# A change to a kernel

A Trainium2 kernel in Tile for eight cores. Each change is traced through the code before it is run; then its result is given, and at the end why.

## The inputs

From the reference program:

~~~python
kernel_name = 'mk_xattn_ffn_d2_seqx_r4_87c2b9'
~~~

The reference program's inputs, by name, type and shape, before any split over the cores:

~~~text
x: bfloat16 [16, 128, 256]
ctx_1024: bfloat16 [16, 128, 256]
L0_xattn_w_q: bfloat16 [256, 256]
L0_xattn_w_k: bfloat16 [256, 256]
L0_xattn_w_v: bfloat16 [256, 256]
L0_ffn_w12: bfloat16 [8, 1024, 256]
L0_ffn_w3: bfloat16 [8, 256, 512]
L0_ffn_gate_w: bfloat16 [8, 256]
L1_xattn_Wk: bfloat16 [16, 16]
L1_xattn_Wq: bfloat16 [16, 16]
L1_xattn_Wv: bfloat16 [16, 16]
L1_ffn_clip_x: bfloat16 [1]
L1_ffn_clip_down: bfloat16 [1]
L1_ffn_w_gate: bfloat16 [704, 256]
L1_ffn_w_up: bfloat16 [704, 256]
L1_ffn_w_down: bfloat16 [256, 704]
~~~

## The kernel

This version passes the check below. Parts that the changes do not touch are left out, as marked.

~~~python
import numpy as np
import ml_dtypes
from contextlib import ExitStack
from concourse import mybir
from concourse.libnrt import PhysicalAddress, logical_to_physical_core_id
from concourse.kernels.custom_comms.operand import get_peer_info
BF = mybir.dt.bfloat16
F32 = mybir.dt.float32
F16 = mybir.dt.float16
AF = mybir.ActivationFunctionType
OP = mybir.AluOpType
AX = mybir.AxisListType
ET = mybir.EngineType
GROUP = [list(range(8))]
ALL = ("core_a", "core_b", "hbm")
MAGIC = 1536.0
NT = [128] * 5 + [64]
C = 128
def input_shard_spec():
    return {
        "x": (ALL, None, None),
        "ctx_1024": (ALL, None, None),
        "L0_ffn_w12": (ALL, None, None),
        "L0_ffn_w3": (ALL, None, None),
        "L1_ffn_w_gate": (ALL, None),
        "L1_ffn_w_up": (ALL, None),
        "L1_ffn_w_down": (ALL, None),
    }
def chip_core(arm, r):
    n = arm.pa.node_id
    return PhysicalAddress.from_phys(logical_to_physical_core_id(arm.logical - arm.logical % 8 + r, n), node_id=n)
def kernel(tc, ins, outs):
    nc = tc.nc
    V, A, P, G, S = nc.vector, nc.scalar, nc.tensor, nc.gpsimd, nc.sync
# ... lines 35 to 39 left out
    i16[:16] = np.tile(np.eye(16, dtype=np.float32), (1, 8))
    iota = np.tile(np.arange(1, 129, dtype=np.float32), (128, 1))
# ... lines 42 to 50 left out
    with ExitStack() as es:
# ... lines 52 to 56 left out
        def t_(shape, dt, name):
            return sb.tile(shape, dt, name=name)
        def pst(shape, dt=F32):
            return ps.tile(shape, dt, name="mm", tag="mm")
        def yt(i, shape, dt=F32):
            return psy.tile(shape, dt, name=f"y{i}", tag=f"y{i}")
        xs = t_([128, 2, 256], BF, "xs")
        cx = t_([128, 2, 256], BF, "cx")
        CA = t_([128, 256], BF, "CA")
        CB = t_([128, 512], BF, "CB")
        CF = t_([128, 8], F32, "CF")
        S.dma_start(out=CA[:], in_=ca_d[:])
        A.preload_act_table_set("natural_log_exp_and_others")
        S.dma_start(out=xs[:], in_=ins["x"].rearrange("b s d -> s b d"))
        S.dma_start(out=cx[:], in_=ins["ctx_1024"].rearrange("b s d -> s b d"))
        w12 = t_([128, 8, 256], BF, "w12")
        w3 = t_([128, 2, 512], BF, "w3")
        wv_ = ins["L0_ffn_w12"][0].rearrange("(k c p) d -> p c k d", p=128, k=2)
        w12v = w12[:].rearrange("p (c k) d -> p c k d", k=2)
        w3v = ins["L0_ffn_w3"][0].rearrange("(a p) h -> p a h", p=128)
        wq = t_([128, 2, 256], BF, "wq")
        wk = t_([128, 2, 256], BF, "wk")
        wv = t_([128, 2, 256], BF, "wv")
        def ld(eng, w, n):
            eng.dma_start(out=w, in_=ins[n].rearrange("(a p) h -> p a h", p=128))
        ld(S, wq[:], "L0_xattn_w_q")
        S.dma_start(out=w12v[:, 0], in_=wv_[:, 0])
        S.dma_start(out=w3[:, :, 0:128], in_=w3v[:, :, 0:128])
        ld(S, wk[:], "L0_xattn_w_k")
        gw = t_([8, 256], BF, "gw")
        S.dma_start(out=gw[:], in_=ins["L0_ffn_gate_w"][:])
        ld(S, wv[:], "L0_xattn_w_v")
        S.dma_start(out=w12v[:, 1], in_=wv_[:, 1])
        S.dma_start(out=w3[:, :, 128:512], in_=w3v[:, :, 128:512])
        wS = t_([16, 3, 16], BF, "wS")
        for i, n in enumerate(("L1_xattn_Wk", "L1_xattn_Wq", "L1_xattn_Wv")):
            S.dma_start(out=wS[:, i, :], in_=ins[n][:])
        S.dma_start(out=CB[:], in_=cb_d[:])
        for c in range(2, 4):
            S.dma_start(out=w12v[:, c], in_=wv_[:, c])
        S.dma_start(out=CF[:], in_=cf_d[:])
        clip = t_([128, 2], BF, "clip")
        for i, n in enumerate(("L1_ffn_clip_x", "L1_ffn_clip_down")):
            S.dma_start(out=clip[:, i:i + 1], in_=ins[n][:].unsqueeze(0).to_broadcast([128, 1]))
        wgu = t_([88, 2, 256], BF, "wgu")
        for i, n in enumerate(("L1_ffn_w_gate", "L1_ffn_w_up")):
            S.dma_start(out=wgu[:, i, :], in_=ins[n][:])
        wdn = t_([32, 704], BF, "wdn")
        S.dma_start(out=wdn[:], in_=ins["L1_ffn_w_down"][:])
        identb, negm = CA[:, 0:128], CA[:, 128:256]
        i16f, iot, triu_b, bdm = [CB[:, i * 128:(i + 1) * 128] for i in range(4)]
        i16r = i16f[0:16]
        hmk = CF[:, 0:4]
        hom = CF[:, 4:8]
        wz = t_([128, 128], BF, "wz")
        V.memset(wz[:], 0.0)
        eps = t_([128, 1], F32, "eps")
        G.memset(eps[:], 1e-5)
        avg_b = t_([128, 128], BF, "avg_b")
        G.memset(avg_b[:], 1.0 / 256.0)
        ones_b = t_([128, 128], BF, "ones_b")
        G.memset(ones_b[:], 1.0)
        BDk = t_([128, 8, 32], BF, "BDk")
        G.memset(BDk[:], 0.0)
        V1 = t_([128, 2, 16, 17], BF, "V1")
# ... lines 122 to 130 left out
        GU = t_([128, 4, 768], BF, "GU")
# ... lines 132 to 135 left out
        identf = t_([128, 128], F32, "identf")
        hh = t_([128, 6, 256], F32, "hh")
        eo = [t_([128, 7, 256], BF, f"eo{b}") for b in range(2)]
        for b in range(2):
            G.memset(eo[b][:], 0.0)
        sgs = t_([128, 6, 256], F32, "sgs")
        ups = t_([128, 2, 256], F32, "ups")
        def ln_stats(src, nm):
            st = t_([128, 2, 6], F32, nm + "st")
            mv = t_([128, 2, 2], F32, nm + "mv")
            lv = t_([128, 2], F32, nm + "lv")
            rs = t_([128, 2], F32, nm + "rs")
            def stats(b):
                V.bn_stats(out=st[:, b, :], in_=src[:, b, :])
                V.bn_aggr(out=mv[:, b, :], in_=st[:, b, :])
            def rstd(b):
                A.activation(lv[:, b:b + 1], mv[:, b, 1:2], AF.Ln, bias=eps[:])
                A.activation(rs[:, b:b + 1], lv[:, b:b + 1], AF.Exp, scale=-0.5)
            return mv, rs, stats, rstd
        def ln_norm(src, dst, mv, rs, b, view=lambda a: a):
            V.tensor_scalar(dst, view(src[:, b, :]), mv[:, b, 0:1], rs[:, b:b + 1],
                            op0=OP.subtract, op1=OP.mult)
        def tr4(src, p, ident):
            for b in range(2):
                for a in range(2):
                    P.transpose(p[:, a, b * 128:(b + 1) * 128], src[:, b, a * 128:(a + 1) * 128], ident)
        wch = t_([128, 4, 768], BF, "wch")
        wps = {}
        def wtr(c):
            pa = yt(0, [128, 2, 2, 128], BF)
            for a in range(2):
                for k in range(2):
                    P.transpose(pa[:, a, k, :], w12v[:, c, k, a * 128:(a + 1) * 128], identb)
            pb = yt(2, [128, 2, 128], BF)
            for k in range(2):
                P.transpose(pb[:, k, :], w3[:, k, c * 128:(c + 1) * 128], identb)
            wps[c] = pa, pb
        def wev(c):
            pa, pb = wps[c]
            A.copy(wch[:, c, 0:512], pa[:].rearrange("p a k h -> p (a k h)"))
            A.copy(wch[:, c, 512:768], pb[:].rearrange("p k h -> p (k h)"))
        vcp = lambda o, i: V.tensor_copy(o, i)
        acp = lambda o, i: A.copy(o, i)
        wb = [None]
        def warm(n, bank=3):
            if wb[0] is None:
                wb[0] = yt(bank, [128, 512])
            for _ in range(n):
                P.matmul(wb[0][:], lhsT=wz[:], rhs=wz[:].unsqueeze(1).to_broadcast([128, 4, 128]), start=True, stop=True)
        def hilo(hi, lo, f):
            V.tensor_copy(hi, f)
            V.tensor_tensor(lo, f, hi, op=OP.subtract)
        W = [t_([128, 8, 768], BF, f"W{c}") for c in range(4)]
        QW = t_([128, 8, 544], BF, "QW")
        coll = tc.collective(replica_groups=GROUP, shared_outs=[w[:] for w in W] + [QW[:]], sems=5)
        cc = coll.__enter__()
        def share(c):
            cc.remote_dma_broadcast_einops(W[c][:], wch[:, c, :], remote_sem=cc.sems[c], repeat="R p f -> S p R f")
        xsT = t_([128, 2, 256], BF, "xsT")
        cxT = t_([128, 2, 256], BF, "cxT")
        kT = t_([128, 2, 256], BF, "kT")
        qT = t_([128, 2, 256], BF, "qT")
        v = t_([128, 2, 256], BF, "v")
        warm(5)
        wb[0] = None
        px = pst([128, 2, 256], BF)
        tr4(xs, px, identb)
        pc = pst([128, 2, 256], BF)
        tr4(cx, pc, identb)
        mv, rs, st1, rstd = ln_stats(xs, "l1")
        A.copy(cxT[:], pc[:])
        st1(0)
        V.tensor_copy(xsT[:], px[:])
        st1(1)
        pw = pst([128, 256])
        for a in range(2):
            P.matmul(pw[:], lhsT=avg_b[:], rhs=wq[:, a, :], start=a == 0, stop=a == 1)
        wqc = t_([128, 2, 256], BF, "wqc")
        V.tensor_tensor(wqc[:], wq[:], pw[:].unsqueeze(1).to_broadcast([128, 2, 256]), op=OP.subtract)
        wtr(0)
        wev(0)
        share(0)
        G.tensor_copy(wrep[:], wS[:].unsqueeze(2).to_broadcast([16, 3, 8, 16]))
        G.tensor_copy(iox[:], iot.unsqueeze(2).to_broadcast([128, C, 8]))
        G.tensor_copy(identf[:], identb)
        pk = pst([128, 2, 256])
        for m in range(2):
            for a in range(2):
                P.matmul(pk[:, m, :], lhsT=wk[:, a, m * 128:(m + 1) * 128], rhs=cxT[:, a, :],
                         start=a == 0, stop=a == 1)
        pq = pst([128, 2, 256])
        for m in range(2):
            for a in range(2):
                P.matmul(pq[:, m, :], lhsT=wqc[:, a, m * 128:(m + 1) * 128], rhs=xsT[:, a, :],
                         start=a == 0, stop=a == 1)
        V.tensor_copy(kT[:], pk[:])
        A.copy(qT[:], pq[:])
        rstd(0)
        rstd(1)
        rs16 = t_([128, 2], F32, "rs16")
        V.tensor_scalar(rs16[:], rs[:], 1.0 / 16.0, None, op0=OP.mult)
        gT = t_([128, 2, 8], BF, "gT")
        pgt = yt(3, [128, 2, 8], BF)
        for a in range(2):
            P.transpose(pgt[:, a, :], gw[:, a * 128:(a + 1) * 128], identb[0:8, 0:8])
        V.tensor_copy(gT[:], pgt[:])
        wvT = t_([128, 2, 256], BF, "wvT")
        pwt = pst([128, 2, 256], BF)
        for dc in range(2):
            for a in range(2):
                P.transpose(pwt[:, a, dc * 128:(dc + 1) * 128], wv[:, dc, a * 128:(a + 1) * 128], identb)
        pgm = yt(1, [128, 8])
        for a in range(2):
            P.matmul(pgm[:], lhsT=avg_b[:], rhs=gT[:, a, :], start=a == 0, stop=a == 1)
        sc = pst([128, 2, 128])
        for b in range(2):
            bs = slice(b * 128, (b + 1) * 128)
            P.matmul(sc[:, b, :], lhsT=identb, rhs=negm, start=True, stop=False)
            for a in range(2):
                P.matmul(sc[:, b, :], lhsT=qT[:, a, bs], rhs=kT[:, a, bs], start=False, stop=a == 1)
        V.tensor_copy(wvT[:], pwt[:])
        gcf = t_([128, 2, 8], F32, "gcf")
        ghl = t_([128, 2, 16], BF, "ghl")
        V.tensor_tensor(gcf[:], gT[:], pgm[:].unsqueeze(1).to_broadcast([128, 2, 8]), op=OP.subtract)
        nmx = t_([128, 2], F32, "nmx")
        nmr = t_([128, 2], F32, "nmr")
        V.tensor_reduce(out=nmx[:], in_=sc[:], axis=AX.X, op=OP.max, negate=True)
        V.tensor_copy(ghl[:, :, 0:8], gcf[:])
        V.tensor_tensor(nmr[:], nmx[:], rs16[:], op=OP.mult)
        V.tensor_tensor(ghl[:, :, 8:16], gcf[:], ghl[:, :, 0:8], op=OP.subtract)
        pr = t_([128, 2, 128], BF, "pr")
        ssum = t_([128, 2], F32, "ssum")
        for b in range(2):
            A.activation(pr[:, b, :], sc[:, b, :], AF.Exp, scale=rs16[:, b:b + 1], bias=nmr[:, b:b + 1],
                         accum_out=ssum[:, b:b + 1])
        pv = pst([128, 2, 256])
        for b in range(2):
            for a in range(2):
                P.matmul(pv[:, b, :], lhsT=cxT[:, a, b * 128:(b + 1) * 128], rhs=wv[:, a, :],
                         start=a == 0, stop=a == 1)
        pwg = yt(3, [128, 2, 8])
        for dc in range(2):
            for i, (hl, a) in enumerate(((0, 0), (0, 1), (1, 0), (1, 1))):
                P.matmul(pwg[:, dc, :], lhsT=wvT[:, a, dc * 128:(dc + 1) * 128], rhs=ghl[:, a, hl * 8:hl * 8 + 8],
                         start=i == 0, stop=i == 3)
        pgx = yt(1, [128, 2, 8])
        for b in range(2):
            for i, (hl, a) in enumerate(((0, 0), (0, 1), (1, 0), (1, 1))):
                P.matmul(pgx[:, b, :], lhsT=xsT[:, a, b * 128:(b + 1) * 128], rhs=ghl[:, a, hl * 8:hl * 8 + 8],
                         start=i == 0, stop=i == 3)
        wtr(1)
        wgl = t_([128, 2, 16], BF, "wgl")
        hilo(wgl[:, :, 0:8], wgl[:, :, 8:16], pwg[:])
# ... lines 289 to 291 left out
        rsum = t_([128, 2], F32, "rsum")
        V.reciprocal(rsum[:], ssum[:])
        pT = t_([128, 2, 128], BF, "pT")
        pp = pst([128, 2, 128], BF)
        for b in range(2):
            P.transpose(pp[:, b, :], pr[:, b, :], identb)
        pvg = yt(3, [128, 2, 8])
        for b in range(2):
            for i, (hl, a) in enumerate(((0, 0), (0, 1), (1, 0), (1, 1))):
# ... lines 301 to 304 left out
        hilo(vg[:, :, 0:8], vg[:, :, 8:16], pvg[:])
        wev(1)
        share(1)
        pga = yt(1, [128, 2, 8])
        for b in range(2):
            for i in range(2):
                P.matmul(pga[:, b, :], lhsT=pT[:, b, :], rhs=vg[:, b, i * 8:i * 8 + 8], start=i == 0, stop=i == 1)
        po = pst([128, 2, 256])
        for b in range(2):
            P.matmul(po[:, b, :], lhsT=pT[:, b, :], rhs=v[:, b, :], start=True, stop=True)
        wtr(2)
        wev(2)
        share(2)
        x1 = t_([128, 2, 256], F32, "x1")
        gsb = t_([128, 2, 8], F32, "gsb")
        m8 = t_([128, 2, 8], F32, "m8")
        sel = t_([128, 2, 8], BF, "sel")
        for b in range(2):
            V.scalar_tensor_tensor(gsb[:, b, :], pga[:, b, :], rsum[:, b:b + 1], xsg[:, b, :], op0=OP.mult, op1=OP.add)
        for b in range(2):
            V.max(out=m8[:, b, :], in_=gsb[:, b, :])
        V.tensor_tensor(sel[:], gsb[:], m8[:, :, 1:2].to_broadcast([128, 2, 8]), op=OP.is_ge)
        for b in range(2):
            V.scalar_tensor_tensor(x1[:, b, :], po[:, b, :], rsum[:, b:b + 1], xs[:, b, :],
                                   op0=OP.mult, op1=OP.add)
        rk = yt(3, [128, 2, 8])
        P.matmul(rk[:, 0, :], lhsT=triu_b, rhs=sel[:, 0, :], start=True, stop=True)
        P.matmul(rk[:, 1, :], lhsT=triu_b, rhs=sel[:, 1, :], start=True, stop=False)
        P.matmul(rk[:, 1, :], lhsT=ones_b[:], rhs=sel[:, 0, :], start=False, stop=True)
        warm(1, 1)
        wtr(3)
        warm(9, 1)
        wb[0] = None
        slot = t_([128, 2, 8], BF, "slot")
        mv, rs, st1, rstd = ln_stats(x1, "l2")
        st1(0)
        V.tensor_tensor(slot[:], rk[:], sel[:], op=OP.mult)
        st1(1)
        rstd(0)
        rstd(1)
        xn2 = t_([128, 2, 256], BF, "xn2")
        Pm = t_([128, 2, C, 8], BF, "Pm")
        def onehot(b):
            V.tensor_tensor(Pm[:, b], iox[:], slot[:, b, :].unsqueeze(1).to_broadcast([128, C, 8]), op=OP.is_equal)
        mrs = t_([128, 1], F32, "mrs")
        onehot(0)
        V.scalar_tensor_tensor(mrs[:], mv[:, 1, 0:1], -1.0, rs[:, 1:2], op0=OP.mult, op1=OP.mult)
        ln_norm(x1, xn2[:, 0, :], mv, rs, 0)
        onehot(1)
        A.activation(xn2[:, 1, :], x1[:, 1, :], AF.Identity, scale=rs[:, 1:2], bias=mrs[:])
        wev(3)
        share(3)
        A.preload_act_table_set("silu_and_others")
        BDv = t_([128, 128], BF, "BDv")
        KTp = t_([128, 4, 256], BF, "KTp")
        KM = t_([128, 4, 2, 4, 128], BF, "KM")
        def prep_bd():
            p = pst([128, 2, 128])
            r2 = lambda i: wrep[:, i].rearrange("p a b -> p (a b)")
            P.matmul(p[:, 0, :], lhsT=r2(0), rhs=r2(1), start=True, stop=True)
            P.matmul(p[:, 1, :], lhsT=r2(2), rhs=i16r, start=True, stop=True)
            V.scalar_tensor_tensor(BDk[:, :, 0:16], p[:, 0, :].rearrange("p (h d) -> p h d", d=16), 0.25,
                                   bdm.rearrange("p (h d) -> p h d", d=16), op0=OP.mult, op1=OP.mult)
            V.tensor_tensor(BDv[:], p[:, 1, :], bdm, op=OP.mult)
        def prep_kt(a):
            p = pst([128, 2, 256])
            for s in range(2):
                P.matmul(p[:, s, :], lhsT=BDk[:, 4 * s:4 * s + 4, :].rearrange("p a b -> p (a b)"), rhs=cxT[:, a, :],
                         start=True, stop=True)
            A.copy(KTp[:, 2 * a:2 * a + 2, :], p[:])
        def prep_km(j):
            for h in range(4):
                G.tensor_scalar(KM[:, j, :, h, :], KTp[:, j, :].rearrange("p (b k) -> p b k", b=2),
                                hmk[:, h:h + 1], hom[:, h:h + 1], op0=OP.mult, op1=OP.add)
        def prep_v():
            p = pst([128, 2, 256])
            for b in range(2):
                for a in range(2):
                    P.matmul(p[:, b, a * 128:(a + 1) * 128], lhsT=cxT[:, a, b * 128:(b + 1) * 128], rhs=BDv[:],
                             start=True, stop=True)
            A.copy(V1[:, :, :, 0:16], p[:].rearrange("p b (h d) -> p b h d", d=16))
        prep_bd()
        xg = t_([128, 2, 8, C], BF, "xg")
        def dispatch(g, a):
            p = pst([128, 4, C])
            for b in range(2):
                P.matmul(p[:], lhsT=xn2[:, b, a * 128:(a + 1) * 128],
                         rhs=Pm[:, b, :, g * 4:g * 4 + 4].rearrange("p c e -> p e c"), start=b == 0, stop=b == 1)
            (acp if a == 0 else vcp)(xg[:, a, g * 4:g * 4 + 4, :], p[:])
        dps = [pst([128, 4, C]) for _ in range(4)]
        for b in range(2):
            for i in range(4):
                g, a = divmod(i, 2)
                P.matmul(dps[i][:], lhsT=xn2[:, b, a * 128:(a + 1) * 128],
                         rhs=Pm[:, b, :, g * 4:g * 4 + 4].rearrange("p c e -> p e c"), start=b == 0, stop=b == 1)
        z = t_([128, 2], F32, "z")
# ... lines 401 to 403 left out
        wg = t_([128, 2, 8], BF, "wg")
        def gates1():
            V.tensor_tensor(z[:], m8[:, :, 0], m8[:, :, 1], op=OP.subtract)
            V.tensor_tensor(z[:], z[:], rs[:], op=OP.mult)
            A.activation(th[:], z[:], AF.Tanh, scale=0.5)
        def gates2(b):
            if b == 0:
                V.tensor_scalar(p2[:], th[:], -0.5, 0.5, op0=OP.mult, op1=OP.add)
            V.tensor_scalar(wa[:, b, :], gsb[:, b, :], m8[:, b, 0:1], th[:, b:b + 1], op0=OP.is_ge, op1=OP.mult)
            V.scalar_tensor_tensor(wg[:, b, :], wa[:, b, :], p2[:, b:b + 1], sel[:, b, :], op0=OP.add, op1=OP.mult)
        gates1()
        for i in range(4):
            g, a = divmod(i, 2)
            (acp if a == 0 else vcp)(xg[:, a, g * 4:g * 4 + 4, :], dps[i][:])
        PmT = t_([128, 2, 8, 128], BF, "PmT")
        Pw = t_([128, 2, C, 8], BF, "Pw")
        def weigh(b):
            G.tensor_tensor(Pw[:, b], Pm[:, b], wg[:, b, :].unsqueeze(1).to_broadcast([128, C, 8]), op=OP.mult)
        def pmt(b, g):
            p = pst([128, 4, 128], BF)
            for e in range(4):
                P.transpose(p[:, e, :], Pw[:, b, :, g * 4 + e], identb)
            A.copy(PmT[:, b, g * 4:g * 4 + 4], p[:])
        flag = t_([1, 1], mybir.dt.int32, "flag")
        cmx = t_([1, 1], F32, "cmx")
# ... lines 429 to 433 left out
        def bound1():
            V.tensor_copy(selb[:], hmk)
            V.tensor_tensor(sq[:], KTp[:], KTp[:], op=OP.mult)
        def bound2():
            p = pst([128, 8, 4])
            for i in range(8):
                j, b = divmod(i, 2)
                P.matmul(p[:, i, :], lhsT=sq[:, j, b * 128:(b + 1) * 128], rhs=selb[:], start=True, stop=True)
            V.tensor_reduce(out=nmx4[:], in_=p[:], axis=AX.XY, op=OP.max)
        def bound3():
            p = pst([1, 136])
            P.matmul(p[:, 0:128], lhsT=nmx4[:], rhs=identf[:], start=True, stop=True)
            for b in range(2):
                P.matmul(p[:, 128:136], lhsT=ones_b[:, 0:1], rhs=sel[:, b, :], start=b == 0, stop=b == 1)
            V.tensor_reduce(out=nm1[:], in_=p[:, 0:128], axis=AX.X, op=OP.max)
            V.tensor_reduce(out=cmx[:], in_=p[:, 128:136], axis=AX.X, op=OP.max)
            V.tensor_scalar(f1[:], cmx[:], C + 0.5, None, op0=OP.is_gt)
            V.scalar_tensor_tensor(flag[:], nm1[:], 24.0, f1[:], op0=OP.is_gt, op1=OP.add)
# ... lines 452 to 461 left out
        def q_amax(i):
            V.tensor_reduce(out=qam[:, i:i + 1], in_=wgu[:, i, :], axis=AX.X, op=OP.max, apply_absolute_value=True)
        def d_amax(i):
            V.tensor_reduce(out=dam[:, i:i + 1], in_=wdn[:, i * 352:(i + 1) * 352], axis=AX.X, op=OP.max,
                            apply_absolute_value=True)
        def q_scale():
            V.tensor_scalar(qsc[:], qam[:], 1.0 / 127.0, None, op0=OP.mult)
            V.reciprocal(qiv[:], qsc[:])
        def d_scale():
            V.tensor_tensor(dsc[:], dam[:, 0:1], dam[:, 1:2], op=OP.max)
            V.tensor_scalar(dsc[:], dsc[:], 1.0 / 127.0, None, op0=OP.mult)
            V.reciprocal(div[:], dsc[:])
        def q_up(i):
            A.activation(qu[:, i, :], wgu[:, i, :], AF.Identity, scale=qiv[:, i:i + 1], bias=mg[0:88])
        def d_up():
            V.tensor_scalar(du[:], wdn[:], div[:], MAGIC, op0=OP.mult, op1=OP.add)
        def q_down(i):
            V.tensor_scalar(qq[:, i, :], qu[:, i, :], MAGIC, qsc[:, i:i + 1], op0=OP.subtract, op1=OP.mult)
        def d_down():
            d3 = du[:].rearrange("p (r i) -> p r i", r=8)
            V.tensor_scalar(dq[:, 0:640].rearrange("p (j r i) -> p r j i", j=5, r=8),
                            d3[:, :, 0:80].rearrange("p r (j i) -> p r j i", j=5), MAGIC, dsc[:],
                            op0=OP.subtract, op1=OP.mult)
            V.tensor_scalar(dq[:, 640:704].rearrange("p (r i) -> p r i", r=8), d3[:, :, 80:88], MAGIC, dsc[:],
                            op0=OP.subtract, op1=OP.mult)
        def q_tr():
            p = pst([128, 4, 88], BF)
            for i in range(2):
                for a in range(2):
                    P.transpose(p[:, i * 2 + a, :], qq[:, i, a * 128:(a + 1) * 128], identb[0:88, 0:88])
            A.copy(qsh[:, 0:352], p[:].rearrange("p a i -> p (a i)"))
        def d_tr():
            p = pst([128, 6, 32], BF)
            for j in range(6):
                P.transpose(p[0:NT[j], j, :], dq[:, 128 * j:128 * j + NT[j]], identb[0:32, 0:32])
            A.copy(qsh[:, 352:512], p[:, 0:5, :].rearrange("p a i -> p (a i)"))
            A.copy(qsh[0:64, 512:544], p[0:64, 5, :])
        scl = t_([128, 2], F32, "scl")
        idscl = t_([128, 2, 128], F32, "idscl")
        def prep_scl():
            A.activation(scl[:], clip[:], AF.Tanh, scale=0.5)
            V.tensor_scalar(scl[:], scl[:], 0.5 / 127.0, 0.5 / 127.0, op0=OP.mult, op1=OP.add)
            for i in range(2):
                V.tensor_scalar(idscl[:, i, :], identf[:], scl[:, i:i + 1], None, op0=OP.mult)
        def many(*fs):
            def f():
                for g in fs:
                    g()
            return f
        L = lambda f, *a: (lambda: f(*a))
        fill = [
            many(L(gates2, 0), L(weigh, 0), L(prep_kt, 0)), many(L(gates2, 1), L(weigh, 1), L(prep_kt, 1)),
            many(prep_v, L(q_amax, 0)), many(L(q_amax, 1), q_scale), many(L(q_up, 0), L(d_amax, 0)),
            many(L(q_up, 1), L(d_amax, 1)), many(d_scale, L(pmt, 0, 0)), many(L(q_down, 0), L(pmt, 0, 1)),
            many(L(q_down, 1), L(pmt, 1, 0)), many(d_up, L(pmt, 1, 1)), many(q_tr, d_down), many(d_tr, bound1),
            many(prep_scl, bound2), bound3,
        ]
        y = [yt(i, [128, 2, 256]) for i in range(4)]
        steps = [(c, ep) for c in range(4) for ep in range(4)]
        hds = {}
        for c in range(4):
            cc.wait_inc(cc.sems[c], 16, acquire=[W[c][:]])
        def front(i):
            c, ep = steps[i]
            hp = pst([128, 2, 2, C])
            for e in range(2):
                for k in range(2):
                    for a in range(2):
                        o = a * 256 + k * 128
                        P.matmul(hp[:, e, k, :], lhsT=W[c][:, 2 * ep + e, o:o + 128], rhs=xg[:, a, 2 * ep + e, :],
                                 start=a == 0, stop=a == 1)
            sl = wkp.tile([128, 2, C], BF, name="sl")
            A.activation(sl[:], hp[:, :, 0, :], AF.Silu)
            hd = wkp.tile([128, 2, C], BF, name="hd")
            V.tensor_tensor(hd[:], sl[:], hp[:, :, 1, :], op=OP.mult)
            hds[i] = hd
        ysb = t_([128, 8, 256], BF, "ysb")
        def back(i):
            c, ep = steps[i]
            for e in range(2):
                P.matmul(y[ep][:, e, :], lhsT=hds[i][:, e, :], rhs=W[c][:, 2 * ep + e, 512:768],
                         start=(c == 0 and e == 0), stop=(c == 3 and e == 1), skip_group_check=True)
            if c == 3:
                for e in range(2):
                    (acp if e == 0 else vcp)(ysb[:, 2 * ep + e, :], y[ep][:, e, :])
        for i in range(16):
            front(i)
            if i >= 2:
                back(i - 2)
            if i < len(fill):
                fill[i]()
            if i in (1, 2):
                prep_km(2 * i - 2)
                prep_km(2 * i - 1)
            if i == 12:
                cc.remote_dma_broadcast_einops(QW[:], qsh[:], remote_sem=cc.sems[4], repeat="R p f -> S p R f")
                cc.wait_inc(cc.sems[4], 16, acquire=[QW[:]])
                coll.__exit__(None, None, None)
        for q in range(4):
            G.tensor_copy(GU[:, q, 0:640].rearrange("p (j r i) -> p r j i", j=5, r=8),
                          QW[:, :, q * 88:q * 88 + 80].rearrange("p r (j i) -> p r j i", j=5))
# ... lines 563 to 565 left out
        x2 = t_([128, 2, 256], F32, "x2")
        def mix(pm, e0, e1, bs=(0, 1)):
            for b in bs:
                for e in range(e0, e1):
                    P.matmul(pm[b][:], lhsT=PmT[:, b, e, :], rhs=ysb[:, e, :], start=e == 0, stop=e == 7)
        back(14)
        pm = [pst([128, 256]) for _ in range(2)]
        mix(pm, 0, 2)
        back(15)
        A.preload_act_table_set("natural_log_exp_and_others")
        mix(pm, 2, 8)
        mv3, rs3, stats3, rstd3 = ln_stats(x2, "l3")
        for b in range(2):
            V.tensor_tensor(x2[:, b, :], pm[b][:], x1[:, b, :], op=OP.add)
            stats3(b)
            rstd3(b)
        warm(6)
        def overflow():
            A.preload_act_table_set("silu_and_others")
            V.tensor_scalar(slot[:], slot[:], float(C), None, op0=OP.subtract)
            for b in range(2):
                V.tensor_tensor(Pm[:, b], iox[:], slot[:, b, :].unsqueeze(1).to_broadcast([128, C, 8]), op=OP.is_equal)
                weigh(b)
                for g in range(2):
                    pmt(b, g)
# ... lines 591 to 593 left out
            for e in range(8):
                yo = yt(e % 3, [128, 256])
                for c in range(4):
                    hp = pst([128, 2, C])
# ... lines 598 to 601 left out
                    sl = wkp.tile([128, 2, C], BF, name="sl")
                    hd = wkp.tile([128, 2, C], BF, name="hd")
# ... lines 604 to 615 left out
        PT = [t_([128, 16, 128], BF, f"PT{b}") for b in range(2)]
# ... lines 617 to 619 left out
        def trp(b, j0, j1, eng):
            p = pst([128, j1 - j0, 128], BF)
            for j in range(j0, j1):
                P.transpose(p[:, j - j0, :], xn3p[:, b, 4 * j:4 * j + 4, :].rearrange("p a b -> p (a b)"), identb)
            eng(xp3[b][:, j0:j1, :], p[:])
        def scores(b, j):
            p = yt(j, [128, 4, 128]) if b == 0 and j < 3 else pst([128, 4, 128])
            for h in range(4):
                P.matmul(p[:, h, :], lhsT=KM[:, j, b, h, :], rhs=xp3[b][:, j, :], start=True, stop=True)
            A.activation(PT[b][:, 4 * j:4 * j + 4, :], p[:], AF.Exp)
# ... lines 630 to 636 left out
        def ln4a(b):
            V.bn_aggr(out=mv4[:, b, :], in_=st4[:, b, 0:2 if b else 1])
            A.activation(lv4[:, b:b + 1], mv4[:, b, 1:2], AF.Ln, bias=eps[:])
            A.activation(rs4[:, b:b + 1], lv4[:, b:b + 1], AF.Exp, scale=-0.5)
        def ln4b(b):
            ln_norm(x3, xn4[:, b, :], mv4, rs4, b)
        def ln4c(b):
            V.tensor_reduce(out=m42[:, b:b + 1], in_=xn4[:, b, :], axis=AX.X, op=OP.max, apply_absolute_value=True)
# ... lines 645 to 649 left out
            def f1():
                V.reciprocal(rc[:, b, hs], p[:, :, 16:17])
            def f2():
                V.tensor_tensor(tmp[:, b, hs], p[:, :, 0:16], rc[:, b, hs].to_broadcast([128, h1 - h0, 16]), op=OP.mult)
            def f3():
                V.tensor_tensor(x3[:, b, gs], tmp[:, b, hs].rearrange("p a b -> p (a b)"), x2[:, b, gs], op=OP.add)
            def f4():
                V.bn_stats(out=st4[:, b, h0 // 8, :], in_=x3[:, b, gs])
            return f1, f2, f3, f4
        def stage3(shift):
# ... lines 660 to 671 left out
            trp(0, 2, 4, acp)
            trp(1, 0, 4, vcp)
            for b in range(2):
                for j in range(4):
                    scores(b, j)
            a1, a2, a3, a4 = av(0, 0, 16, 0)
            warm(3)
            b1, b2, b3, b4 = av(1, 0, 8, 1)
            warm(3)
            c1, c2, c3, c4 = av(1, 8, 16, 2)
            warm(6)
            for f in (a1, a2, a3, b1, a4, b2, L(ln4a, 0), b3, b4, c1, L(ln4b, 0), c2, L(ln4c, 0), c3, c4, L(ln4a, 1)):
                f()
# ... lines 685 to 689 left out
        with cmp.Else():
            stage3(False)
        def global_max(m, nm):
            p = pst([128, 128])
            P.matmul(p[:], lhsT=m[:].to_broadcast([128, 128]), rhs=idscl[:, int(nm == "g2"), :], start=True, stop=True)
            if nm == "g1":
                pd_init(0)
                pd_init(1)
                warm(2)
            else:
                warm(5)
            mm = t_([128, 1], F32, nm + "mm")
            V.tensor_reduce(out=mm[:], in_=p[:], axis=AX.X, op=OP.max)
            ev = t_([128, 8, 1], F32, nm + "ev")
            with tc.collective(replica_groups=GROUP, shared_outs=[ev[:]], sems=1) as cc:
                (r,) = cc.sems
                cc.remote_dma_broadcast_einops(ev[:], mm[:], remote_sem=r, repeat="R p f -> S p R f")
                cc.wait_inc(r, 16, acquire=[ev[:]])
            gm = t_([128, 1], F32, nm + "gm")
            V.tensor_reduce(out=gm[:], in_=ev[:].rearrange("p r f -> p (r f)"), axis=AX.X, op=OP.max)
            return gm
        xp = [yt(2, [128, 256]), pst([128, 256])]
        A.preload_act_table_set("silu_and_others")
        V.tensor_tensor(m4[:], m42[:, 0:1], m42[:, 1:2], op=OP.max)
        for b in range(2):
            warm(2)
            for a in range(2):
                P.transpose(xp[a][:, b * 128:(b + 1) * 128], xn4[:, b, a * 128:(a + 1) * 128], identf)
        pd = [yt(b, [128, 256]) for b in range(2)]
        def pd_init(b):
            for j in range(6):
                P.matmul(pd[b][:], lhsT=cm[:], rhs=QW[:, :, 352 + 32 * j:384 + 32 * j], start=j == 0, stop=False,
                         skip_group_check=True)
        gm = global_max(m4, "g1")
        sx = gm
        isx = t_([128, 1], F32, "isx")
        V.reciprocal(isx[:], sx[:])
        xu = t_([128, 2, 256], F16, "xu")
        xq = t_([128, 2, 256], BF, "xq")
        A.activation(xu[:, 0, :], xp[0][:], AF.Copy, bias=MAGIC, scale=isx[:])
        V.tensor_scalar(xu[:, 1, :], xp[1][:], isx[:], MAGIC, op0=OP.mult, op1=OP.add)
        V.tensor_scalar(xu[:], xu[:], MAGIC + 127.0, MAGIC - 128.0, op0=OP.min, op1=OP.max)
        V.tensor_scalar(xq[:], xu[:], MAGIC, None, op0=OP.subtract)
        ev_ = {}
        def mm_gu(j):
            p = pst([128, 2, 256])
            for k in range(2):
                for a in range(2):
                    P.matmul(p[:, k, :], lhsT=GU[:, k * 2 + a, 128 * j:128 * j + 128], rhs=xq[:, a, :],
                             start=a == 0, stop=a == 1)
            sg = sgs[:, j, :]
            A.activation(sg, p[:, 0, :], AF.Silu, scale=sx[:])
            if j in (1, 3):
                A.activation(ups[:, j // 2, :], p[:, 1, :], AF.Copy, scale=sx[:])
                G.tensor_tensor(hh[:, j, :], ups[:, j // 2, :], sg, op=OP.mult)
            ev_[j] = p
        def mul(j):
            V.scalar_tensor_tensor(hh[:, j, :], ev_[j][:, 1, :], sx[:], sgs[:, j, :], op0=OP.mult, op1=OP.mult)
        def red(j):
            V.tensor_reduce(out=hm_[:, j:j + 1], in_=hh[:, j, :], axis=AX.X, op=OP.max, apply_absolute_value=True)
        wb[0] = None
        for f, j in ((mm_gu, 0), (mul, 0), (mm_gu, 1), (red, 0), (mm_gu, 2), (mul, 2), (mm_gu, 3), (red, 1), (mm_gu, 4), (red, 2),
                     (mm_gu, 5), (mul, 4), (mul, 5), (red, 3), (red, 4), (red, 5)):
            f(j)
        warm(6)
        m5 = t_([128, 1], F32, "m5")
        V.tensor_reduce(out=m5[:], in_=hm_[:], axis=AX.X, op=OP.max)
        gm2 = global_max(m5, "g2")
        sh = gm2
        ish = t_([128, 1], F32, "ish")
        V.reciprocal(ish[:], sh[:])
        hu = t_([128, 6, 256], F16, "hu")
        ob = t_([128, 2, 256], BF, "ob")
        for b in range(2):
            bs = slice(b * 128, (b + 1) * 128)
            A.activation(hu[:, 4:6, bs], hh[:, 4:6, bs], AF.Copy, bias=MAGIC, scale=ish[:])
            V.tensor_scalar(hu[:, 0:4, bs], hh[:, 0:4, bs], ish[:], MAGIC, op0=OP.mult, op1=OP.add)
            V.tensor_scalar(hu[:, :, bs], hu[:, :, bs], MAGIC + 127.0, MAGIC - 128.0, op0=OP.min, op1=OP.max)
            for j in range(6):
                P.matmul(pd[b][:], lhsT=hu[:, j, bs], rhs=QW[:, :, 352 + 32 * j:384 + 32 * j], start=False, stop=j == 5,
                         skip_group_check=True)
        for b in range(2):
            V.scalar_tensor_tensor(ob[:, b, :], pd[b][:], sh[:], x3[:, b, :], op0=OP.mult, op1=OP.add)
        ov = outs[0].rearrange("(r a) p d -> p a r d", a=2)
        with tc.collective(replica_groups=GROUP, shared_outs=[e[:] for e in eo], sems=2) as cc:
            for arm in tc.SwitchCoreId([ET.Pool]):
                rank = arm.logical % 8
                if rank:
                    to = get_peer_info(arm.pa, chip_core(arm, 0))
                    for b in range(2):
                        cc.remote_dma(eo[b][:, rank - 1, :], ob[:, b, :], remote_sem=cc.sems[b], pid=to.peer_pid,
                                      routing_id=to.peer_routing_id, dma_engine_mask=to.peer_dma_mask)
                else:
                    cc.wait_entry_barrier(synchronizes=[e[:] for e in eo])
                    inc = sum(get_peer_info(chip_core(arm, r), arm.pa).peer_dma_mask.bit_count() for r in range(1, 8))
                    for b in range(2):
                        cc.wait_inc(cc.sems[b], inc, acquire=[eo[b][:]])
        for b in range(2):
            S.dma_start(out=ov[:, b, 0, :], in_=ob[:, b, :])
# ... lines 789 to 791 left out
~~~

## The check

Each version is built for the chip and then run in the instruction-level simulator with its race detector on. The run must end, and the outputs must be finite and agree with the reference within bounds. A version can fail by a data race, a semaphore race, a deadlock, NaN or inf, wrong values, a read of memory that it has not written, or a refusal by the build. The simulator fills memory that was never written with NaN and refuses most reads of bytes that still belong to an earlier tile. Tile gives a tile its slot at its first write; tiles of one tag take their slots in the order in which the code first writes them, while other ready work may be reordered; a deadlock over slots is found when the kernel is built.

## Change 1, to the kernel above

~~~diff
--- before.py
+++ after.py
@@ -86,12 +86,12 @@
         gw = t_([8, 256], BF, "gw")
         S.dma_start(out=gw[:], in_=ins["L0_ffn_gate_w"][:])
         ld(S, wv[:], "L0_xattn_w_v")
-        S.dma_start(out=w12v[:, 1], in_=wv_[:, 1])
-        S.dma_start(out=w3[:, :, 128:512], in_=w3v[:, :, 128:512])
         wS = t_([16, 3, 16], BF, "wS")
         for i, n in enumerate(("L1_xattn_Wk", "L1_xattn_Wq", "L1_xattn_Wv")):
             S.dma_start(out=wS[:, i, :], in_=ins[n][:])
         S.dma_start(out=CB[:], in_=cb_d[:])
+        S.dma_start(out=w12v[:, 1], in_=wv_[:, 1])
+        S.dma_start(out=w3[:, :, 128:512], in_=w3v[:, :, 128:512])
         for c in range(2, 4):
             S.dma_start(out=w12v[:, c], in_=wv_[:, c])
         S.dma_start(out=CF[:], in_=cf_d[:])
@@ -112,6 +112,8 @@
         V.memset(wz[:], 0.0)
         eps = t_([128, 1], F32, "eps")
         G.memset(eps[:], 1e-5)
+        ln16 = t_([128, 1], F32, "ln16")
+        G.memset(ln16[:], -2.772588722239781)
         avg_b = t_([128, 128], BF, "avg_b")
         G.memset(avg_b[:], 1.0 / 256.0)
         ones_b = t_([128, 128], BF, "ones_b")
@@ -170,6 +172,14 @@
             for k in range(2):
                 P.transpose(pb[:, k, :], w3[:, k, c * 128:(c + 1) * 128], identb)
             wps[c] = pa, pb
+        def wone(c):
+            p = pst([128, 768], BF)
+            for a in range(2):
+                for k in range(2):
+                    P.transpose(p[:, (2 * a + k) * 128:(2 * a + k + 1) * 128], w12v[:, c, k, a * 128:(a + 1) * 128], identb)
+            for k in range(2):
+                P.transpose(p[:, 512 + k * 128:640 + k * 128], w3[:, k, c * 128:(c + 1) * 128], identb)
+            A.copy(wch[:, c, :], p[:])
         def wev(c):
             pa, pb = wps[c]
             A.copy(wch[:, c, 0:512], pa[:].rearrange("p a k h -> p (a k h)"))
@@ -207,6 +217,10 @@
         st1(0)
         V.tensor_copy(xsT[:], px[:])
         st1(1)
+        rs16 = t_([128, 2], F32, "rs16")
+        lv1 = t_([128, 2], F32, "lv1")
+        A.activation(lv1[:], mv[:, :, 1], AF.Ln, bias=eps[:])
+        A.activation(rs16[:], lv1[:], AF.Exp, scale=-0.5, bias=ln16[:])
         pw = pst([128, 256])
         for a in range(2):
             P.matmul(pw[:], lhsT=avg_b[:], rhs=wq[:, a, :], start=a == 0, stop=a == 1)
@@ -223,19 +237,15 @@
             for a in range(2):
                 P.matmul(pk[:, m, :], lhsT=wk[:, a, m * 128:(m + 1) * 128], rhs=cxT[:, a, :],
                          start=a == 0, stop=a == 1)
-        pq = pst([128, 2, 256])
+        V.tensor_copy(kT[:], pk[:])
         for m in range(2):
+            pq = yt(1 + 2 * m, [128, 256])
             for a in range(2):
-                P.matmul(pq[:, m, :], lhsT=wqc[:, a, m * 128:(m + 1) * 128], rhs=xsT[:, a, :],
+                P.matmul(pq[:], lhsT=wqc[:, a, m * 128:(m + 1) * 128], rhs=xsT[:, a, :],
                          start=a == 0, stop=a == 1)
-        V.tensor_copy(kT[:], pk[:])
-        A.copy(qT[:], pq[:])
-        rstd(0)
-        rstd(1)
-        rs16 = t_([128, 2], F32, "rs16")
-        V.tensor_scalar(rs16[:], rs[:], 1.0 / 16.0, None, op0=OP.mult)
+            A.copy(qT[:, m, :], pq[:])
         gT = t_([128, 2, 8], BF, "gT")
-        pgt = yt(3, [128, 2, 8], BF)
+        pgt = pst([128, 2, 8], BF)
         for a in range(2):
             P.transpose(pgt[:, a, :], gw[:, a * 128:(a + 1) * 128], identb[0:8, 0:8])
         V.tensor_copy(gT[:], pgt[:])
@@ -244,24 +254,24 @@
         for dc in range(2):
             for a in range(2):
                 P.transpose(pwt[:, a, dc * 128:(dc + 1) * 128], wv[:, dc, a * 128:(a + 1) * 128], identb)
-        pgm = yt(1, [128, 8])
-        for a in range(2):
-            P.matmul(pgm[:], lhsT=avg_b[:], rhs=gT[:, a, :], start=a == 0, stop=a == 1)
         sc = pst([128, 2, 128])
         for b in range(2):
             bs = slice(b * 128, (b + 1) * 128)
             P.matmul(sc[:, b, :], lhsT=identb, rhs=negm, start=True, stop=False)
             for a in range(2):
                 P.matmul(sc[:, b, :], lhsT=qT[:, a, bs], rhs=kT[:, a, bs], start=False, stop=a == 1)
+        pgm = yt(1, [128, 8])
+        for a in range(2):
+            P.matmul(pgm[:], lhsT=avg_b[:], rhs=gT[:, a, :], start=a == 0, stop=a == 1)
         V.tensor_copy(wvT[:], pwt[:])
         gcf = t_([128, 2, 8], F32, "gcf")
         ghl = t_([128, 2, 16], BF, "ghl")
-        V.tensor_tensor(gcf[:], gT[:], pgm[:].unsqueeze(1).to_broadcast([128, 2, 8]), op=OP.subtract)
         nmx = t_([128, 2], F32, "nmx")
         nmr = t_([128, 2], F32, "nmr")
         V.tensor_reduce(out=nmx[:], in_=sc[:], axis=AX.X, op=OP.max, negate=True)
+        V.tensor_tensor(gcf[:], gT[:], pgm[:].unsqueeze(1).to_broadcast([128, 2, 8]), op=OP.subtract)
+        V.tensor_tensor(nmr[:], nmx[:], rs16[:], op=OP.mult)
         V.tensor_copy(ghl[:, :, 0:8], gcf[:])
-        V.tensor_tensor(nmr[:], nmx[:], rs16[:], op=OP.mult)
         V.tensor_tensor(ghl[:, :, 8:16], gcf[:], ghl[:, :, 0:8], op=OP.subtract)
         pr = t_([128, 2, 128], BF, "pr")
         ssum = t_([128, 2], F32, "ssum")
@@ -312,9 +322,6 @@
         po = pst([128, 2, 256])
         for b in range(2):
             P.matmul(po[:, b, :], lhsT=pT[:, b, :], rhs=v[:, b, :], start=True, stop=True)
-        wtr(2)
-        wev(2)
-        share(2)
         x1 = t_([128, 2, 256], F32, "x1")
         gsb = t_([128, 2, 8], F32, "gsb")
         m8 = t_([128, 2, 8], F32, "m8")
@@ -331,29 +338,27 @@
         P.matmul(rk[:, 0, :], lhsT=triu_b, rhs=sel[:, 0, :], start=True, stop=True)
         P.matmul(rk[:, 1, :], lhsT=triu_b, rhs=sel[:, 1, :], start=True, stop=False)
         P.matmul(rk[:, 1, :], lhsT=ones_b[:], rhs=sel[:, 0, :], start=False, stop=True)
-        warm(1, 1)
-        wtr(3)
-        warm(9, 1)
+        wtr(2)
+        wev(2)
+        share(2)
+        warm(5, 1)
         wb[0] = None
         slot = t_([128, 2, 8], BF, "slot")
         mv, rs, st1, rstd = ln_stats(x1, "l2")
         st1(0)
         V.tensor_tensor(slot[:], rk[:], sel[:], op=OP.mult)
+        rstd(0)
         st1(1)
-        rstd(0)
         rstd(1)
         xn2 = t_([128, 2, 256], BF, "xn2")
         Pm = t_([128, 2, C, 8], BF, "Pm")
         def onehot(b):
             V.tensor_tensor(Pm[:, b], iox[:], slot[:, b, :].unsqueeze(1).to_broadcast([128, C, 8]), op=OP.is_equal)
-        mrs = t_([128, 1], F32, "mrs")
-        onehot(0)
-        V.scalar_tensor_tensor(mrs[:], mv[:, 1, 0:1], -1.0, rs[:, 1:2], op0=OP.mult, op1=OP.mult)
-        ln_norm(x1, xn2[:, 0, :], mv, rs, 0)
-        onehot(1)
-        A.activation(xn2[:, 1, :], x1[:, 1, :], AF.Identity, scale=rs[:, 1:2], bias=mrs[:])
-        wev(3)
-        share(3)
+        mrs = t_([128, 2], F32, "mrs")
+        for b in range(2):
+            V.scalar_tensor_tensor(mrs[:, b:b + 1], mv[:, b, 0:1], -1.0, rs[:, b:b + 1], op0=OP.mult, op1=OP.mult)
+            A.activation(xn2[:, b, :], x1[:, b, :], AF.Identity, scale=rs[:, b:b + 1], bias=mrs[:, b:b + 1])
+            onehot(b)
         A.preload_act_table_set("silu_and_others")
         BDv = t_([128, 128], BF, "BDv")
         KTp = t_([128, 4, 256], BF, "KTp")
@@ -383,7 +388,6 @@
                     P.matmul(p[:, b, a * 128:(a + 1) * 128], lhsT=cxT[:, a, b * 128:(b + 1) * 128], rhs=BDv[:],
                              start=True, stop=True)
             A.copy(V1[:, :, :, 0:16], p[:].rearrange("p b (h d) -> p b h d", d=16))
-        prep_bd()
         xg = t_([128, 2, 8, C], BF, "xg")
         def dispatch(g, a):
             p = pst([128, 4, C])
@@ -411,10 +415,12 @@
                 V.tensor_scalar(p2[:], th[:], -0.5, 0.5, op0=OP.mult, op1=OP.add)
             V.tensor_scalar(wa[:, b, :], gsb[:, b, :], m8[:, b, 0:1], th[:, b:b + 1], op0=OP.is_ge, op1=OP.mult)
             V.scalar_tensor_tensor(wg[:, b, :], wa[:, b, :], p2[:, b:b + 1], sel[:, b, :], op0=OP.add, op1=OP.mult)
-        gates1()
         for i in range(4):
             g, a = divmod(i, 2)
             (acp if a == 0 else vcp)(xg[:, a, g * 4:g * 4 + 4, :], dps[i][:])
+            if i == 1:
+                gates1()
+        prep_bd()
         PmT = t_([128, 2, 8, 128], BF, "PmT")
         Pw = t_([128, 2, C, 8], BF, "Pw")
         def weigh(b):
@@ -510,7 +516,7 @@
             return f
         L = lambda f, *a: (lambda: f(*a))
         fill = [
-            many(L(gates2, 0), L(weigh, 0), L(prep_kt, 0)), many(L(gates2, 1), L(weigh, 1), L(prep_kt, 1)),
+            many(L(gates2, 0), L(gates2, 1), L(wone, 3), L(share, 3), L(weigh, 0), L(weigh, 1)), L(prep_kt, 0), L(prep_kt, 1),
             many(prep_v, L(q_amax, 0)), many(L(q_amax, 1), q_scale), many(L(q_up, 0), L(d_amax, 0)),
             many(L(q_up, 1), L(d_amax, 1)), many(d_scale, L(pmt, 0, 0)), many(L(q_down, 0), L(pmt, 0, 1)),
             many(L(q_down, 1), L(pmt, 1, 0)), many(d_up, L(pmt, 1, 1)), many(q_tr, d_down), many(d_tr, bound1),
@@ -542,8 +548,7 @@
                 P.matmul(y[ep][:, e, :], lhsT=hds[i][:, e, :], rhs=W[c][:, 2 * ep + e, 512:768],
                          start=(c == 0 and e == 0), stop=(c == 3 and e == 1), skip_group_check=True)
             if c == 3:
-                for e in range(2):
-                    (acp if e == 0 else vcp)(ysb[:, 2 * ep + e, :], y[ep][:, e, :])
+                (acp if ep % 2 else vcp)(ysb[:, 2 * ep:2 * ep + 2, :], y[ep][:])
         for i in range(16):
             front(i)
             if i >= 2:
@@ -553,7 +558,7 @@
             if i in (1, 2):
                 prep_km(2 * i - 2)
                 prep_km(2 * i - 1)
-            if i == 12:
+            if i == 13:
                 cc.remote_dma_broadcast_einops(QW[:], qsh[:], remote_sem=cc.sems[4], repeat="R p f -> S p R f")
                 cc.wait_inc(cc.sems[4], 16, acquire=[QW[:]])
                 coll.__exit__(None, None, None)
@@ -573,10 +578,13 @@
         mix(pm, 0, 2)
         back(15)
         A.preload_act_table_set("natural_log_exp_and_others")
-        mix(pm, 2, 8)
+        mix(pm, 2, 4)
+        mix(pm, 4, 6)
+        mix(pm, 6, 8)
         mv3, rs3, stats3, rstd3 = ln_stats(x2, "l3")
         for b in range(2):
             V.tensor_tensor(x2[:, b, :], pm[b][:], x1[:, b, :], op=OP.add)
+        for b in range(2):
             stats3(b)
             rstd3(b)
         warm(6)
@@ -693,11 +701,12 @@
             p = pst([128, 128])
             P.matmul(p[:], lhsT=m[:].to_broadcast([128, 128]), rhs=idscl[:, int(nm == "g2"), :], start=True, stop=True)
             if nm == "g1":
+                xtr(1)
                 pd_init(0)
                 pd_init(1)
-                warm(2)
+                warm(5)
             else:
-                warm(5)
+                warm(8)
             mm = t_([128, 1], F32, nm + "mm")
             V.tensor_reduce(out=mm[:], in_=p[:], axis=AX.X, op=OP.max)
             ev = t_([128, 8, 1], F32, nm + "ev")
@@ -711,10 +720,11 @@
         xp = [yt(2, [128, 256]), pst([128, 256])]
         A.preload_act_table_set("silu_and_others")
         V.tensor_tensor(m4[:], m42[:, 0:1], m42[:, 1:2], op=OP.max)
-        for b in range(2):
-            warm(2)
+        def xtr(b):
             for a in range(2):
                 P.transpose(xp[a][:, b * 128:(b + 1) * 128], xn4[:, b, a * 128:(a + 1) * 128], identf)
+        xtr(0)
+        warm(4)
         pd = [yt(b, [128, 256]) for b in range(2)]
         def pd_init(b):
             for j in range(6):
@@ -740,11 +750,11 @@
             sg = sgs[:, j, :]
             A.activation(sg, p[:, 0, :], AF.Silu, scale=sx[:])
             if j in (1, 3):
-                A.activation(ups[:, j // 2, :], p[:, 1, :], AF.Copy, scale=sx[:])
+                A.copy(ups[:, j // 2, :], p[:, 1, :])
                 G.tensor_tensor(hh[:, j, :], ups[:, j // 2, :], sg, op=OP.mult)
             ev_[j] = p
         def mul(j):
-            V.scalar_tensor_tensor(hh[:, j, :], ev_[j][:, 1, :], sx[:], sgs[:, j, :], op0=OP.mult, op1=OP.mult)
+            V.tensor_tensor(hh[:, j, :], ev_[j][:, 1, :], sgs[:, j, :], op=OP.mult)
         def red(j):
             V.tensor_reduce(out=hm_[:, j:j + 1], in_=hh[:, j, :], axis=AX.X, op=OP.max, apply_absolute_value=True)
         wb[0] = None
@@ -755,19 +765,22 @@
         m5 = t_([128, 1], F32, "m5")
         V.tensor_reduce(out=m5[:], in_=hm_[:], axis=AX.X, op=OP.max)
         gm2 = global_max(m5, "g2")
-        sh = gm2
+        sh = t_([128, 1], F32, "sh")
         ish = t_([128, 1], F32, "ish")
-        V.reciprocal(ish[:], sh[:])
+        V.reciprocal(ish[:], gm2[:])
         hu = t_([128, 6, 256], F16, "hu")
         ob = t_([128, 2, 256], BF, "ob")
         for b in range(2):
             bs = slice(b * 128, (b + 1) * 128)
             A.activation(hu[:, 4:6, bs], hh[:, 4:6, bs], AF.Copy, bias=MAGIC, scale=ish[:])
             V.tensor_scalar(hu[:, 0:4, bs], hh[:, 0:4, bs], ish[:], MAGIC, op0=OP.mult, op1=OP.add)
+        for b in range(2):
+            bs = slice(b * 128, (b + 1) * 128)
             V.tensor_scalar(hu[:, :, bs], hu[:, :, bs], MAGIC + 127.0, MAGIC - 128.0, op0=OP.min, op1=OP.max)
             for j in range(6):
                 P.matmul(pd[b][:], lhsT=hu[:, j, bs], rhs=QW[:, :, 352 + 32 * j:384 + 32 * j], start=False, stop=j == 5,
                          skip_group_check=True)
+        V.tensor_tensor(sh[:], gm2[:], sx[:], op=OP.mult)
         for b in range(2):
             V.scalar_tensor_tensor(ob[:, b, :], pd[b][:], sh[:], x3[:, b, :], op0=OP.mult, op1=OP.add)
         ov = outs[0].rearrange("(r a) p d -> p a r d", a=2)
~~~

### Trace

1. The diff, hunk by hunk.
 - Loads: `w12v[:, 1]` and `w3[:, :, 128:512]` are issued after `wS` and `CB`.
 - New tile `ln16` [128,1], written by `G.memset`.
 - New `wone(c)`: one `mm` PSUM tile [128,768] BF, six transposes, one `A.copy` into `wch[:, c, :]`.
 - `rs16` is now made by Ln then Exp through `lv1`. The two l1 `rstd` calls are gone.
 - `pq` becomes two tiles, tags `y1` and `y3`. `pgt` moves to `mm`. `pgm` follows `sc`.
 - `wtr/wev/share(2)` move after `rk`. `wtr/wev/share(3)` become `wone(3)`, `share(3)` in `fill[0]`. The warm calls change.
 - `mrs` becomes [128,2], and both halves of `xn2` are made on ScalarE.
 - `prep_bd` moves after the `dps` copies, and `gates1` moves among them.
 - `fill` gains one entry, and the QW send moves from trip 12 to 13.
 - `ysb` is copied two experts at a time.
 - `mix` is split into three calls, and the l3 statistics go to a second loop.
 - `xtr` splits the `xp` transposes around `global_max`.
 - `hh` loses its factor `sx`, and `sh` becomes `gm2*sx`. The `hu` loop is split.

2. Loads. The moved pieces have the same sources and destinations. Column blocks 1 to 3 of `w3` are first read by `wtr(1)`, `wtr(2)` and `wone(3)`, and Tile orders each read after its DMA by data dependency. Nothing else writes those bytes.

3. `rs16`. Exp(-0.5·Ln(var+1e-5) − 2.7725887) equals rstd/16, since ln 16 = 2.7725887. `ln16` is written before use, and `mv[:, :, 1]` is [128,2] with both halves written by `st1(0)` and `st1(1)`. Both functions are in the preloaded set; the Trainium skill's page "ScalarE: Activation LUTs" names a set holding exp and ln. Does anyone still read the unwritten l1 `rs`? The printed readers before the rebinding at "l2" were only the removed `rs16` line. Lines 289 to 291 and 301 to 304 are unseen. In the printed lines `gsb` comes from `pga`, `rsum` and `xsg`, and `z` is multiplied by the l2 `rs`, so the logits appear to be unnormalised there and need no l1 `rs`.

4. Tags `y1` and `y3`. Order on y3: the warm tile, `pq` m=1, `pwg`, `pvg`, `rk`, then `y[3]`. Order on y1: `pq` m=0, `pgm`, `pgx`, `pga`, the warm tile of `warm(5, 1)`, `y[1]`. Each predecessor's last reader precedes its successor: `A.copy(qT[:, m, :], pq[:])` before `pgm` and `pwg`, `gcf` before `pgx`, the `gsb` instruction before the warm tile, `slot` before `y[3]`. `wb[0]` is None at `warm(5, 1)`, because the first warm was followed by `wb[0] = None`.

5. `mm` tags in the first section: px, pc, pw, pk, pgt, pwt, sc, pv. With four slots (the count is in omitted lines), pgt, pwt, sc and pv take the slots that px, pc, pw and pk free after `xsT`, `cxT`, `wqc` and `kT`. None of those readers depends on a later tile. `sc` needs `qT`, whose own PSUM tiles use only the y tags. No cycle forms.

6. `y0` and `y2`: `wtr(0)`, `wtr(1)`, `wtr(2)`, each followed by its `wev`, then `y[0]` and `y[2]`. `wtr(3)` is gone, so nothing is left pending there.

7. `xn2`. `mrs[:, b]` = −mean·rs, and Identity gives x·rs − mean·rs for each b. `rs` is written by `rstd(b)` beforehand. `dispatch` matmuls read `xn2` and `Pm` after both are written.

8. `prep_bd` after the copies: its tile needs a slot freed by one of the `dps` tiles, whose readers come earlier in code. `BDk` is read by `prep_kt(0)`, now in `fill[1]`, and `BDv` by `prep_v` in `fill[3]`. Both follow.

9. `fill` by hand. Trip 0: gates, `wone(3)`, `share(3)`, `weigh`. Trip 1: `prep_kt(0)` writes `KTp[:, 0:2]`, then `prep_km(0)` and `prep_km(1)` read j=0,1. Trip 2: `prep_kt(1)` writes `KTp[:, 2:4]`, then j=2,3. `pmt(0,0)` runs at 7. `q_tr` is at 11 and `d_tr` at 12, so `qsh` is complete before the send at 13. `bound1` at 12, `bound2` at 13, `bound3` at 14; the length is 15 and the loop has 16 trips. Every entry runs.

10. `wone(3)`. 768 BF elements are 1536 bytes, inside one bank. Each transpose writes 128 even columns: offsets 0, 128, 256, 384 for (a,k), then 512 and 640. That is the layout `wev` gave, and `front` reads `o = a*256 + k*128`, which agrees.

11. Is `share(3)` stuck behind its own wait? `cc.wait_inc(cc.sems[c], 16, acquire=[W[c][:]])` for c=0..3 is written before `front(0)`, and `share(3)` comes from `fill[0]` after it. Semaphore 3 reaches 16 only when the peers have sent. If one in-order queue carried both the wait on `cc.sems[3]` and the later send, all eight cores would stop there. The last collective calls both `remote_dma` and `wait_inc` inside `SwitchCoreId([ET.Pool])`, so Pool can carry both; outside an arm the printed lines do not name the engine of either. The data side has no cycle: `wone(3)` needs PE after `front(0)`, which needs only W[0]; W[3] is first read at `front(12)`; `share(3)` reads `wch[:, 3, :]`, written by `A.copy`. The wait for c=3 is needed only by trip 12. The Trainium skill does not say where such a wait sits. This remains open as the main risk.

12. `ysb`: `y[ep][:]` is [128,2,256] and the destination slice is [128,2,256]. Experts 2ep and 2ep+1 are both covered, and `mix(pm, 0, 2)` reads the ep=0 copy made by `back(12)`. The three-part split covers e=2..7, with stop at e=7.

13. `xtr`: `xp[1]` is first written in `xtr(0)`, before the `p` of `global_max`, the same order as the `tile()` calls. `xtr(1)` writes columns 128 to 255 of both tiles before `xu` reads them. Per the skill's PSUM page, a start clears bits and not data, so b=0 columns survive. `wb[0]` still holds the y3 tile, and pd uses y0 and y1.

14. Scale: `hh` is now up_raw·silu(gate·sx). `gm2` is linear in `hh`, so `hh*ish` is unchanged, and `sh = gm2*sx` restores the factor at `ob`. `sx` is still live. All of `hu` for each b is written before its clamp and matmuls. VectorE reads a single PSUM input in the new `mul`.

15. Weighing. Values, slots and bytes all close on the printed lines. The riskiest new access is `share(3)` issued after the wait on semaphore 3. The code gives it no data dependency on W[3]'s arrival, the first reader being `front(12)`, so it can complete if the wait does not hold the sending queue. Should that wait block Pool in program order, a deadlock would be met first. The forecast leans to a pass, with D as the alternative.

Verdict before the run: it passes the check (chance of passing: 64 in 100).

### Result

The version deadlocked.

~~~text
concourse.bass_interp.DeadlockException: Deadlock detected!
 Core 6 deadlocked waiting for Sem110 (DVE_88), sem=66 is_ge 89 in instruction I-861
 Core 6 deadlocked waiting for Sem104 (collective_3_88), sem=0 is_ge 16 in instruction I-6645
 Core 2 deadlo
~~~

## Trying a fix

The second line of the message has core 6 waiting for Sem104 (collective_3_88) at 0 of 16, likely `cc.sems[3]`; the message is cut at core 2. By default, as called here, `cc.wait_inc` holds no engine. It makes each later access of `W[3]` on this core wait for the count. The change moves `share(3)` into `fill[0]`, after that declaration, and the send names `W[3][:]` as its destination. So every core's send waits for 16 that only these sends can supply, two from each of eight. The DVE line (66 of 89, I-861) is likely a follower, stalled behind the stuck send. A repair must announce sem 3 after `share(3)` and before `front(12)` reads `W[3]`. Placing the announcement directly behind the send keeps the late `wone(3)`. The printed sends of slots 0 to 2, `QW` and `ev` already precede their waits.

~~~diff
--- before.py
+++ after.py
@@ -517,5 +517,7 @@
         L = lambda f, *a: (lambda: f(*a))
         fill = [
-            many(L(gates2, 0), L(gates2, 1), L(wone, 3), L(share, 3), L(weigh, 0), L(weigh, 1)), L(prep_kt, 0), L(prep_kt, 1),
+            many(L(gates2, 0), L(gates2, 1), L(wone, 3), L(share, 3),
+                 lambda: cc.wait_inc(cc.sems[3], 16, acquire=[W[3][:]]),
+                 L(weigh, 0), L(weigh, 1)), L(prep_kt, 0), L(prep_kt, 1),
             many(prep_v, L(q_amax, 0)), many(L(q_amax, 1), q_scale), many(L(q_up, 0), L(d_amax, 0)),
             many(L(q_up, 1), L(d_amax, 1)), many(d_scale, L(pmt, 0, 0)), many(L(q_down, 0), L(pmt, 0, 1)),
@@ -526,5 +528,5 @@
         steps = [(c, ep) for c in range(4) for ep in range(4)]
         hds = {}
-        for c in range(4):
+        for c in range(3):
             cc.wait_inc(cc.sems[c], 16, acquire=[W[c][:]])
         def front(i):
~~~

The send of `W[3]` now depends only on `A.copy` into `wch[:, 3, :]` and on the entry of the collective, as the other three do. Slot 3 is still announced once with 16, at trip 0, ahead of the reads in `front(12)` and `back(12)`. No tile or byte is added. What remains is a fault that the deadlock hid: the left-out lines, the l1 `rs` that is no longer written, or the moved scale. The last two closed in the trace on the printed lines, so a pass is likelier. Chance of passing: 80 in 100.

The patched version passed the check.

The pass confirms that announcing slot 3 directly behind its send removes the deadlock; the patched version was not run on a chip. The patch cures the fault and gives up nothing that the change set out to do: `wone(3)` and `share(3)` stay in `fill[0]`. The two hunks together move only the declaration of slot 3, so the pass bears out that the wait at 0 of 16 was the one on `cc.sems[3]`. That the DVE line follows from the stuck send remains a reading, which the pass fits.

## Why change 1 failed

The deciding rule comes from the tools' settled behaviour: by default, as called here, `cc.wait_inc` executes nothing and makes this core's later reads and writes of the buffers in `acquire=` wait for the count. A broadcast that names such a buffer as its destination counts as a later write. Before the change `share(3)` stood well ahead of the loop, so the send carried no such wait.

A chip would likely hang too (not run): the waits are in the program, and the Trainium skill's page on debugging hangs lists unsatisfiable semaphore waits as a cause.

The trace in hindsight. Step 11 went wrong. It found the right pair, `share(3)` after the wait on semaphore 3, but tested it as a queue question: "if one in-order queue carried both the wait on `cc.sems[3]` and the later send". The declaration holds no queue. It then said "The data side has no cycle", listing `wch[:, 3, :]` as what the send reads and `front(12)` as the first reader of `W[3]`. It never counted the send's own destination, `W[c][:]` in `cc.remote_dma_broadcast_einops(W[c][:], wch[:, c, :], ...)`, as a later write of the acquired buffer.

Step 15 repeated that as "no data dependency on W[3]'s arrival". Both claims are false. So is step 11's "The wait for c=3 is needed only by trip 12", since the send in trip 0 is held by it as well, and so is step 15's inference that the send "can complete if the wait does not hold the sending queue".

The printed code showed the safe order in several places. Among them, before the change all four `share` calls stood ahead of the loop, and the `QW` broadcast still stands directly before `cc.wait_inc(cc.sems[4], 16, acquire=[QW[:]])`. Comparing `share(3)` with that pair would have exposed the inversion. The check's statement that other ready work may be reordered gave no relief, since the send itself was not ready.

To carry over. When a change moves a broadcast past a `wait_inc` that acquires the broadcast's own destination, treat the send as a later write of that buffer: if every core's send waits for the peers' sends, the count stays at 0. Check that the broadcasts that supply a count precede, in code order, the `wait_inc` that acquires their destination for that count. A later send into the same buffer may rightly wait for a count that earlier sends supply.
